# A change to a kernel

A Trainium2 kernel in Tile. Each change is traced through the code before it is run; then its result is given, and at the end why.

## The inputs

From the reference program:

~~~python
kernel_name = 'mk_macaron_d1_jaxref_r4_75b678'
_drawn_inputs = setup_inputs
def setup_inputs(seed: int=0):
    np.random.seed(seed)
    _w = jnp.asarray
    def _L0_attn_setup():
        import jax, jax.numpy as jnp
        import numpy as np
        D_MODEL = 256
        D_K = 256
        B = 4
        T = 512
        key = jax.random.key(seed)
        k_x, k_q, k_k, k_v = jax.random.split(key, 4)
        s = 1.0 / np.sqrt(D_MODEL)
        return {'x': jax.random.normal(k_x, (B, T, D_MODEL), dtype=jnp.float32), 'Wq': jax.random.normal(k_q, (D_MODEL, D_K), dtype=jnp.float32) * s, 'Wk': jax.random.normal(k_k, (D_MODEL, D_K), dtype=jnp.float32) * s, 'Wv': jax.random.normal(k_v, (D_MODEL, D_K), dtype=jnp.float32) * s}
    _L0_attn_in = _L0_attn_setup()
    def _L0_ffn_setup():
        import jax, jax.numpy as jnp
        import numpy as np
        BLOCK = 16
        _GRID = jnp.array([0.0, 0.5, 1.0, 1.5, 2.0, 3.0, 4.0, 6.0], dtype=jnp.float32)
        _MID = jnp.array([0.25, 0.75, 1.25, 1.75, 2.5, 3.5, 5.0], dtype=jnp.float32)
        def fp4_quant_dequant(x):
            shape = x.shape
            xb = x.reshape(shape[:-1] + (shape[-1] // BLOCK, BLOCK))
            scale = jnp.max(jnp.abs(xb), axis=-1, keepdims=True) / 6.0
            scale = jnp.maximum(scale, jnp.float32(1e-12))
            xn = xb / scale
            idx = jnp.searchsorted(_MID, jnp.abs(xn))
            q = _GRID[idx] * jnp.sign(xn) * scale
            return q.reshape(shape)
        def fp4_linear(x, w):
            xq = fp4_quant_dequant(x)
            wq = fp4_quant_dequant(w)
            return jnp.einsum('bsk,nk->bsn', xq, wq)
        key = jax.random.key(seed)
        k1, k2, k3, k4 = jax.random.split(key, 4)
        H, I = (256, 704)
        x = jax.random.normal(k1, (4, 1024, H), dtype=jnp.float32)
        w_gate = jax.random.normal(k2, (I, H), dtype=jnp.float32) * 0.02
        w_up = jax.random.normal(k3, (I, H), dtype=jnp.float32) * 0.02
        w_down = jax.random.normal(k4, (H, I), dtype=jnp.float32) * 0.02
        return {'x': x, 'w_gate': w_gate, 'w_up': w_up, 'w_down': w_down}
    _L0_ffn_in = _L0_ffn_setup()
    _d = {'L0_attn_x': _L0_attn_in['x'], 'L0_attn_Wq': _L0_attn_in['Wq'], 'L0_attn_Wk': _L0_attn_in['Wk'], 'L0_attn_Wv': _L0_attn_in['Wv'], 'L0_ffn_w_gate': _L0_ffn_in['w_gate'], 'L0_ffn_w_up': _L0_ffn_in['w_up'], 'L0_ffn_w_down': _L0_ffn_in['w_down']}
    _x0 = _d['L0_attn_x']
    _d['L0_attn_x'] = jax.random.normal(jax.random.fold_in(jax.random.key(seed), 1), (4, 2048, 256), dtype=_x0.dtype)
    del _x0
    return _d
def setup_inputs(seed=0):
    import zlib
    import numpy as np
    out = dict(_drawn_inputs(seed))
    spreads = {}
    factors = {}
    for name, (base, spread) in spreads.items():
        noise = np.random.default_rng([zlib.crc32(name.encode()), seed]).standard_normal(out[name].shape)
        drawn = base * np.exp(spread * noise) if base else spread * noise
        out[name] = jnp.asarray(drawn.astype(out[name].dtype))
    for name, factor in factors.items():
        out[name] = (out[name] * factor).astype(out[name].dtype)
    return out
~~~

## The kernel

This version passes the check below.

~~~python
from contextlib import ExitStack
import concourse.bass as bass
import concourse.tile as tile
from concourse import bass_isa, mybir
from concourse._compat import with_exitstack
F32 = mybir.dt.float32
F16 = mybir.dt.float16
BF16 = mybir.dt.bfloat16
I32 = mybir.dt.int32
U16 = mybir.dt.uint16
AF = mybir.ActivationFunctionType
ALU = mybir.AluOpType
AX = mybir.AxisListType
PSUM = bass.MemoryType.PSUM
P = 128
D = 256
DF = 704
BLK = 16
XB = D // BLK
HB = DF // BLK
UH = DF // 2
G = 512
TPG = G // P
PPG = G // (2 * P)
NKD = 17
PB = 8
DOWN = 2.0**-14
NUDGE = 1.0 + 3.0 * 2.0**-10
ROUND = 1.5 * 2.0**32
UPB = 1.0 + 2.0**-22
FIX = 1.0 - 2.0**-21
C6 = UPB / 6.0
CLAMP = 1e-12 * UPB
EXPO = 0x7F800000
LN2 = 0.6931471805599453
def upper(ap):
    return ap.bitcast(BF16).rearrange("p (n two) -> p n two", two=2)[:, :, 1]
@with_exitstack
def macaron(ctx: ExitStack, tc: tile.TileContext, x, wqT, wkT, wv, wgu, wdn, out):
    nc = tc.nc
    V, S, T, GP, SY = nc.vector, nc.scalar, nc.tensor, nc.gpsimd, nc.sync
    B, N, _ = x.shape
    NG = N // G
    NPR = N // (2 * P)
    const = ctx.enter_context(tc.tile_pool(name="const", bufs=1))
    wguT = const.tile([P, 2, 2, 2 * DF], F16, name="wguT")
    wdT = const.tile([P, 2, NKD, P], F16, name="wdT")
    a16 = const.tile([P, 2, 2, D], F16, name="a16")
    wv16 = const.tile([P, 2, 2, D], F16, name="wv16")
    mask = const.tile([P, P], F32, name="mask")
    mhalf = const.tile([P, 2], F32, name="mhalf")
    GP.memset(mhalf, -0.5)
    GP.memset(mask, 0.0)
    GP.affine_select(
        out=mask, in_=mask, pattern=[[-1, P]], compare_op=ALU.is_ge, fill=-3.0e38,
        base=0, channel_multiplier=1,
    )
    MX_G, MX_U, MX_D, MX_V, MX_A = range(5)
    mx = const.tile([P, 5], F32, name="mx")
    ma = const.tile([P, 5], F32, name="ma")
    eb = const.tile([P, 5], F32, name="eb")
    cw = const.tile([P, 5], F32, name="cw")
    cgu = const.tile([P, 2], F32, name="cgu")
    icu = const.tile([P, 1], F32, name="icu")
    kd = const.tile([P, 1], F32, name="kd")
    ksc = const.tile([P, 2], F32, name="ksc")
    kv = const.tile([P, 1], F32, name="kv")
    def quads(lo, hi):
        while lo < hi:
            c, p0 = divmod(lo, P)
            p1 = min(p0 + {0: 128, 32: 32, 64: 64, 96: 32}[p0], p0 + hi - lo)
            yield c, p0, p1
            lo += p1 - p0
    wp = ctx.enter_context(tc.tile_pool(name="wprep", bufs=1)) if False else None
    with tc.tile_pool(name="wprep", bufs=1) as wp, tc.tile_pool(
        name="wps", bufs=2, space=PSUM
    ) as wps:
        qt = wp.tile([P, 2, D], F32, name="qt")
        kt = wp.tile([P, 2, D], F32, name="kt")
        vt = wp.tile([P, 2, D], F32, name="vt")
        gu = wp.tile([P, 11, D], F32, name="gu")
        dn = wp.tile([P, 2, DF], F32, name="dn")
        S.dma_start(gu, wgu.rearrange("(c p) d -> p c d", p=P))
        SY.dma_start(qt, wqT.rearrange("(c p) d -> p c d", p=P))
        SY.dma_start(kt, wkT.rearrange("(c p) d -> p c d", p=P))
        S.dma_start(dn, wdn.rearrange("(c p) d -> p c d", p=P))
        SY.dma_start(vt, wv.rearrange("(c p) d -> p c d", p=P))
        at = wp.tile([P, 2, D], F32, name="at")
        for m in range(2):
            pa = wps.tile([P, D], F32, name="pa")
            for c in range(2):
                T.matmul(pa, qt[:, c, m * P : (m + 1) * P], kt[:, c, :], start=c == 0, stop=c == 1)
            S.copy(at[:, m, :], pa)
        gbm = wp.tile([P, 11, XB], F32, name="gbm")
        dbm = wp.tile([P, 2, HB], F32, name="dbm")
        V.tensor_reduce(
            gbm, gu.rearrange("p r (k b) -> p r b k", b=XB), AX.X, ALU.max, apply_absolute_value=True
        )
        V.tensor_reduce(
            dbm, dn.rearrange("p r (k b) -> p r b k", b=HB), AX.X, ALU.max, apply_absolute_value=True
        )
        rmx = wp.tile([P, 11], F32, name="rmx")
        gmx = wp.tile([P, 2, 11], F32, name="gmx")
        V.memset(gmx, 0.0)
        V.tensor_reduce(rmx, gbm, AX.X, ALU.max)
        for r0 in range(0, 2 * DF, UH):
            for c, p0, p1 in quads(r0, r0 + UH):
                V.tensor_copy(gmx[p0:p1, (r0 // UH) % 2, c : c + 1], rmx[p0:p1, c : c + 1])
        V.tensor_reduce(mx[:, 0:2], gmx, AX.X, ALU.max)
        V.tensor_reduce(mx[:, MX_D : MX_D + 1], dbm, AX.XY, ALU.max)
        V.tensor_reduce(mx[:, MX_V : MX_V + 1], vt, AX.XY, ALU.max, apply_absolute_value=True)
        V.tensor_reduce(mx[:, MX_A : MX_A + 1], at, AX.XY, ALU.max, apply_absolute_value=True)
        GP.partition_all_reduce(ma, mx, P, bass_isa.ReduceOp.max)
        V.tensor_scalar(ma[:, :MX_V], ma[:, :MX_V], 6.0 * CLAMP, None, ALU.max)
        V.tensor_scalar(ma[:, MX_V:], ma[:, MX_V:], 1e-30, None, ALU.max)
        V.tensor_scalar(eb.bitcast(I32), ma.bitcast(I32), EXPO, None, ALU.bitwise_and)
        V.tensor_scalar(cw.bitcast(I32), eb.bitcast(I32), EXPO, None, ALU.bitwise_xor)
        V.tensor_scalar(cgu, eb[:, 0:2], 2.0**-20 * FIX, None, ALU.mult)
        V.reciprocal(icu, cgu[:, 1:2])
        V.tensor_scalar(icu, icu, CLAMP, None, ALU.mult)
        V.tensor_tensor(kd, cgu[:, 1:2], eb[:, MX_D : MX_D + 1], ALU.mult)
        V.tensor_scalar(kd, kd, 2.0**-21 * FIX, None, ALU.mult)
        V.tensor_scalar(ksc[:, 0:1], eb[:, MX_A : MX_A + 1], 2.0**-21, None, ALU.mult)
        V.tensor_scalar(ksc[:, 1:2], eb[:, MX_A : MX_A + 1], -(2.0**-21), None, ALU.mult)
        V.tensor_scalar(kv, eb[:, MX_V : MX_V + 1], 2.0**-6, None, ALU.mult)
        def quantise(w, bm, rsc, nr, nb, dst):
            n = nb * BLK
            sx = wp.tile([P, nr, nb], F32, name=f"wsx{nb}")
            inv = wp.tile([P, nr, nb], F32, name=f"winv{nb}")
            f = wp.tile([P, nr, n], F16, name=f"wf{nb}")
            V.tensor_scalar(sx, bm, C6, CLAMP, ALU.mult, ALU.max)
            V.reciprocal(inv, sx)
            V.tensor_tensor(sx, sx, rsc, ALU.mult)
            V.tensor_scalar(sx, sx, 2.0**24, None, ALU.mult)
            for r in range(nr):
                bc = lambda ap: ap[:, r, None, :].to_broadcast([P, BLK, nb])
                rk = lambda ap: ap.rearrange("p (k b) -> p k b", b=nb)
                V.tensor_tensor(rk(w[:, r, :]), rk(w[:, r, :]), bc(inv), ALU.mult)
                S.activation(f[:, r, :], upper(w[:, r, :]), AF.Copy, scale=DOWN * NUDGE)
                fr = f[:, r, :].bitcast(U16)
                V.tensor_scalar(fr, fr, ROUND, ROUND, ALU.add, ALU.subtract)
                V.tensor_tensor(rk(w[:, r, :]), rk(f[:, r, :]), bc(sx), ALU.mult)
                S.copy(dst[:, r, 0, :], w[:, r, :])
                V.tensor_tensor(dst[:, r, 1, :], w[:, r, :], dst[:, r, 0, :], ALU.subtract)
        rsc = wp.tile([P, 11], F32, name="rsc")
        for r0 in range(0, 2 * DF, UH):
            for c, p0, p1 in quads(r0, r0 + UH):
                V.tensor_copy(rsc[p0:p1, c : c + 1], cw[p0:p1, (r0 // UH) % 2 : (r0 // UH) % 2 + 1])
        gn = wp.tile([P, 11, 2, D], F16, name="gn")
        quantise(gu, gbm, rsc[:, :, None].to_broadcast([P, 11, XB]), 11, XB, gn)
        for c in range(11):
            SY.dma_start_transpose(
                wguT[:, :, :, c * P : (c + 1) * P].rearrange("p a b t -> p (a b) t"),
                gn[:, c, :, :].rearrange("p a d -> p (a d)"),
            )
        dq = wp.tile([P, 2, 2, DF], F16, name="dq")
        quantise(dn, dbm, cw[:, MX_D : MX_D + 1, None].to_broadcast([P, 2, HB]), 2, HB, dq)
        tail = DF - 5 * P
        for m in range(2):
            de = wp.tile([P, 2, P], F16, name="de", bufs=2)
            for a in range(2):
                S.copy(de[:, a, :tail], dq[:, m, a, 5 * P :])
                S.copy(de[:, a, tail:], dq[:, m, a, : P - tail])
            SY.dma_start_transpose(wdT[:, m, 0:5, :], dq[:, m, 0, : 5 * P])
            SY.dma_start_transpose(wdT[:, m, 5:10, :], dq[:, m, 1, : 5 * P])
            SY.dma_start_transpose(wdT[:, m, 10:12, :], de.rearrange("p a t -> p (a t)"))
            SY.dma_start_transpose(wdT[:, m, 12:17, :], dq[:, m, 0, P - tail :])
        cw13 = wp.tile([P, 5], F32, name="cw13")
        V.tensor_scalar(cw13, cw, 2.0**12, None, ALU.mult)
        for w16, w, k in ((a16, at, MX_A), (wv16, vt, MX_V)):
            S.activation(w16[:, 0, :, :], w, AF.Copy, scale=cw13[:, k : k + 1])
            V.scalar_tensor_tensor(
                w16[:, 1, :, :], w, cw13[:, k : k + 1], w16[:, 0, :, :], ALU.mult, ALU.subtract
            )
    xp = ctx.enter_context(tc.tile_pool(name="xp", bufs=2))
    fx = ctx.enter_context(tc.tile_pool(name="fx", bufs=2))
    fh = ctx.enter_context(tc.tile_pool(name="fh", bufs=2))
    sm = ctx.enter_context(tc.tile_pool(name="sm", bufs=4))
    kvp = ctx.enter_context(tc.tile_pool(name="kvp", bufs=5))
    ap_ = ctx.enter_context(tc.tile_pool(name="ap", bufs=2))
    ps_gu = ctx.enter_context(tc.tile_pool(name="ps_gu", bufs=2, space=PSUM))
    ps_sc = ctx.enter_context(tc.tile_pool(name="ps_sc", bufs=2, space=PSUM))
    ps_o = ctx.enter_context(tc.tile_pool(name="ps_o", bufs=2, space=PSUM))
    def layernorm(xt, sums, pre):
        nm = sm.tile([P, 2], F32, name=f"{pre}nm")
        sq = sm.tile([P, 2], F32, name=f"{pre}sq")
        xc = fx.tile([P, 2, D], F32, name=f"{pre}xc")
        junk = fx.tile([P, D], BF16, name=f"{pre}junk", bufs=1)
        S.activation(nm, sums, AF.Copy, scale=-1.0 / D)
        for j in range(2):
            S.activation(xc[:, j, :], xt[:, j, :], AF.Identity, bias=nm[:, j : j + 1])
            S.activation(junk, xc[:, j, :], AF.Square, accum_out=sq[:, j : j + 1])
        ve = sm.tile([P, 2], F32, name=f"{pre}ve")
        rs = sm.tile([P, 2], F32, name=f"{pre}rs")
        r2 = sm.tile([P, 2], F32, name=f"{pre}r2")
        GP.tensor_scalar(ve, sq, 1.0 / D, 1e-5, ALU.mult, ALU.add)
        GP.tensor_tensor(rs, ve, mhalf, ALU.pow)
        GP.tensor_tensor(r2, rs, rs, ALU.mult)
        GP.tensor_tensor(r2, r2, ve, ALU.mult)
        GP.tensor_scalar(r2, r2, -0.5, 1.5, ALU.mult, ALU.add)
        GP.tensor_tensor(rs, rs, r2, ALU.mult)
        return xc, rs
    def ffn_x(xc, rs):
        bm = sm.tile([P, 2, XB], F32, name="xbm")
        V.tensor_reduce(
            bm, xc.rearrange("p j (k b) -> p j b k", b=XB), AX.X, ALU.max, apply_absolute_value=True
        )
        sx = sm.tile([P, 2, XB], F32, name="xs")
        inv = sm.tile([P, 2, XB], F32, name="xinv")
        sh = sm.tile([P, 2, XB], BF16, name="xsh")
        sl = sm.tile([P, 2, XB], F16, name="xsl")
        rb = rs[:, :, None].to_broadcast([P, 2, XB])
        V.tensor_tensor(sx, bm, rb, ALU.mult)
        V.tensor_scalar(sx, sx, C6, CLAMP, ALU.mult, ALU.max)
        V.reciprocal(inv, sx)
        V.tensor_tensor(inv, inv, rb, ALU.mult)
        S.activation(sh, sx, AF.Copy, scale=2.0**23)
        V.scalar_tensor_tensor(sl, sx, 2.0**23, sh, ALU.mult, ALU.subtract)
        xk = xc.rearrange("p j (k b) -> p j k b", b=XB)
        V.tensor_tensor(xk, xk, inv[:, :, None, :].to_broadcast([P, 2, BLK, XB]), ALU.mult)
        f = fx.tile([P, 2, D], F16, name="xf")
        fl = f.rearrange("p j d -> p (j d)")
        S.activation(fl, upper(xc.rearrange("p j d -> p (j d)")), AF.Copy, scale=DOWN * NUDGE)
        V.tensor_scalar(fl.bitcast(U16), fl.bitcast(U16), ROUND, ROUND, ALU.add, ALU.subtract)
        q = fx.tile([P, 2, 2, BLK, XB], F16, name="xq")
        gk = f.rearrange("p j (k b) -> p j k b", b=XB)
        for a, sc in ((0, sh), (1, sl)):
            V.tensor_tensor(q[:, :, a], gk, sc[:, :, None, :].to_broadcast([P, 2, BLK, XB]), ALU.mult)
        qT = fx.tile([P, 8, P], F16, name="xqT")
        SY.dma_start_transpose(qT, q.rearrange("p j h k b -> p (j h k b)"))
        return qT
    def ffn_gu(qT):
        h = fh.tile([P, 2, DF], F32, name="h")
        for j in range(2):
            for u in range(2):
                pu = ps_gu.tile([P, 2, 512], F32, name="pu")
                for s in range(2):
                    c0 = (2 * u + s) * UH
                    for c in range(2):
                        for a in range(2):
                            T.matmul(
                                pu[:, s, :UH], qT[:, 4 * j + c, :], wguT[:, a, c, c0 : c0 + UH],
                                start=c == 0 and a == 0, stop=False,
                            )
                    for c in range(2):
                        T.matmul(
                            pu[:, s, :UH], qT[:, 4 * j + 2 + c, :], wguT[:, 0, c, c0 : c0 + UH],
                            start=False, stop=c == 1,
                        )
                sg = fh.tile([P, UH], F32, name="sg")
                silu(S.activation(sg, pu[:, 0, :UH], AF.Silu, scale=cgu[:, 0:1]))
                V.tensor_tensor(h[:, j, u * UH : (u + 1) * UH], sg, pu[:, 1, :UH], ALU.mult)
        return h
    def ffn_h(h):
        bm = sm.tile([P, 2, HB], F32, name="hbm")
        sx = sm.tile([P, 2, HB], F32, name="hs")
        inv = sm.tile([P, 2, HB], F32, name="hinv")
        sh = sm.tile([P, 2, HB], BF16, name="hsh")
        sl = sm.tile([P, 2, HB], F16, name="hsl")
        mt = sm.tile([P, 1], F32, name="hmt")
        et = sm.tile([P, 1], F32, name="het")
        pt = sm.tile([P, 1], F32, name="hpt")
        V.tensor_reduce(bm, h.rearrange("p j (k b) -> p j b k", b=HB), AX.X, ALU.max, apply_absolute_value=True)
        V.tensor_scalar(sx, bm, C6, icu, ALU.mult, ALU.max, accum_out=mt)
        V.reciprocal(inv, sx)
        hk = h.rearrange("p j (k b) -> p j k b", b=HB)
        V.tensor_tensor(hk, hk, inv[:, :, None, :].to_broadcast([P, 2, BLK, HB]), ALU.mult)
        V.tensor_scalar(et.bitcast(I32), mt.bitcast(I32), EXPO, None, ALU.bitwise_and)
        V.tensor_scalar(pt.bitcast(I32), et.bitcast(I32), EXPO, None, ALU.bitwise_xor)
        S.activation(pt, pt, AF.Copy, scale=2.0**22)
        S.activation(sh, sx, AF.Copy, scale=pt)
        V.scalar_tensor_tensor(sl, sx, pt, sh, ALU.mult, ALU.subtract)
        S.activation(et, et, AF.Copy, scale=kd)
        f = fh.tile([P, 2, DF], F16, name="hf")
        fl = f.rearrange("p j n -> p (j n)")
        S.activation(fl, upper(h.rearrange("p j n -> p (j n)")), AF.Copy, scale=DOWN * NUDGE)
        V.tensor_scalar(fl.bitcast(U16), fl.bitcast(U16), ROUND, ROUND, ALU.add, ALU.subtract)
        q = fh.tile([P, 2, 2, BLK, HB], F16, name="hq")
        gk = f.rearrange("p j (k b) -> p j k b", b=HB)
        for a, sc in ((0, sh), (1, sl)):
            V.tensor_tensor(q[:, :, a], gk, sc[:, :, None, :].to_broadcast([P, 2, BLK, HB]), ALU.mult)
        hT = fh.tile([P, 2, 11, P], F16, name="hT")
        for j in range(2):
            SY.dma_start_transpose(hT[:, j, :, :], q[:, j].rearrange("p h k b -> p (h k b)"))
        return hT, et
    chunks = [(i, i) for i in range(5)] + [(i, 5 + i) for i in range(5)]
    chunks += [(5, 10), (5, 11)] + [(6 + i, 12 + i) for i in range(5)]
    def ffn_down(hT, et, xt, sums):
        for j in range(2):
            po = ps_o.tile([P, 512], F32, name="po")
            for n, (a, b) in enumerate(chunks):
                T.matmul(
                    po[:, :D].rearrange("p (m o) -> p m o", m=2), hT[:, j, a, :], wdT[:, :, b, :],
                    start=n == 0, stop=n == NKD - 1,
                )
            V.scalar_tensor_tensor(
                xt[:, j, :], po[:, :D], et, xt[:, j, :], ALU.mult, ALU.add, accum_out=sums[:, j : j + 1]
            )
    def attn_x(xc, rs, h0, xT):
        r11 = sm.tile([P, 2], F32, name="r11")
        GP.tensor_scalar(r11, rs, 2.0**11, None, ALU.mult)
        xs = fx.tile([P, 2, 2, D], F16, name="xs")
        for j in range(2):
            S.activation(xs[:, j, 0, :], xc[:, j, :], AF.Copy, scale=r11[:, j : j + 1])
            V.scalar_tensor_tensor(
                xs[:, j, 1, :], xc[:, j, :], r11[:, j : j + 1], xs[:, j, 0, :], ALU.mult, ALU.subtract
            )
            t = h0 + j
            SY.dma_start_transpose(
                xT[:, :, :, t * P : (t + 1) * P].rearrange("p a b t -> p (a b) t"),
                xs[:, j].rearrange("p a d -> p (a d)"),
            )
    def attn_vy(h0, xT, vv, y16):
        for t in range(h0, h0 + 2):
            pv = ps_o.tile([P, 512], F32, name="po")
            for n, (xh, wh) in enumerate(((0, 0), (0, 1), (1, 0))):
                for c in range(2):
                    T.matmul(
                        pv[:, :D], xT[:, xh, c, t * P : (t + 1) * P], wv16[:, wh, c, :],
                        start=n == 0 and c == 0, stop=n == 2 and c == 1,
                    )
            S.activation(vv[:, t, 0, :D], pv[:, :D], AF.Copy, scale=2.0**-18)
            V.scalar_tensor_tensor(vv[:, t, 1, :D], pv[:, :D], 2.0**-18, vv[:, t, 0, :D], ALU.mult, ALU.subtract)
        cols = slice(h0 * P, (h0 + 2) * P)
        py = ps_o.tile([P, 2, D], F32, name="po")
        for m in range(2):
            for n, (ah, xh) in enumerate(((0, 0), (0, 1), (1, 0))):
                for c in range(2):
                    T.matmul(
                        py[:, m, :], a16[:, ah, c, m * P : (m + 1) * P], xT[:, xh, c, cols],
                        start=n == 0 and c == 0, stop=n == 2 and c == 1,
                    )
        S.activation(y16[:, 0], py, AF.Copy, scale=2.0**-18)
        V.scalar_tensor_tensor(y16[:, 1], py, 2.0**-18, y16[:, 0], ALU.mult, ALU.subtract)
    def attn_scores(q, j, xts, y16):
        L = (q + 1) * P
        sc = ap_.tile([P, N], F32, name="sc")
        mc = sm.tile([P, NG + 1], F32, name="mc")
        k = 0
        for s0 in range(0, L, G):
            w = min(G, L - s0)
            ps = ps_sc.tile([P, 512], F32, name="ps")
            for n, (yh, xh) in enumerate(((0, 0), (0, 1), (1, 0))):
                for dc in range(2):
                    T.matmul(
                        ps[:, :w], y16[:, yh, dc, j * P : (j + 1) * P], xts[s0 // G][:, xh, dc, :w],
                        start=n == 0 and dc == 0, stop=n == 2 and dc == 1,
                    )
            f = w if s0 + w < L else w - P
            if f:
                V.tensor_scalar(
                    sc[:, s0 : s0 + f], ps[:, :f], 1.0, None, ALU.mult, ALU.max, accum_out=mc[:, k : k + 1]
                )
                k += 1
            if f < w:
                V.tensor_tensor_reduce(
                    sc[:, L - P : L], ps[:, f:w], mask, 1.0, -3.0e38, ALU.add, ALU.max, accum_out=mc[:, k : k + 1]
                )
                k += 1
        nb = sm.tile([P, 1], F32, name="nb")
        mr = mc[:, 0:1]
        if k > 1:
            mr = sm.tile([P, 1], F32, name="mr")
            V.tensor_reduce(mr, mc[:, :k], AX.X, ALU.max)
        V.tensor_scalar(nb, mr, ksc[:, 1:2], 15.0 * LN2, ALU.mult, ALU.add)
        return sc, nb
    def attn_exp(q, sc, nb):
        L = (q + 1) * P
        softexp(S.activation(sc[:, :L], sc[:, :L], AF.Exp, bias=nb, scale=ksc[:, 0:1]))
        pTs = []
        for s0 in range(0, L // P, PB):
            n = min(PB, L // P - s0)
            pp = ap_.tile([P, 2, PB * P], F16, name="pp", bufs=2)
            pT = ap_.tile([P, 2, PB, P], F16, name="pT", bufs=4)
            es = sc[:, s0 * P : (s0 + n) * P]
            S.copy(pp[:, 0, : n * P], es)
            V.tensor_tensor(pp[:, 1, : n * P], es, pp[:, 0, : n * P], ALU.subtract)
            if n == PB:
                SY.dma_start_transpose(pT.rearrange("p a s q -> p (a s) q"), pp.rearrange("p a s -> p (a s)"))
            else:
                for hl in range(2):
                    SY.dma_start_transpose(pT[:, hl, :n, :], pp[:, hl, : n * P])
            pTs.append(pT)
        return pTs
    def attn_pv(q, pTs, vvs, xt, sums):
        nblk = q + 1
        po = ps_o.tile([P, 512], F32, name="po")
        for s in range(nblk):
            v = vvs[s // TPG]
            pT = pTs[s // PB]
            sb = s % TPG
            i = s % PB
            T.matmul(po[:, : D + 1], pT[:, 0, i, :], v[:, sb, 0, : D + 1], start=s == 0, stop=False)
            T.matmul(po[:, :D], pT[:, 0, i, :], v[:, sb, 1, :D], start=False, stop=False)
            T.matmul(po[:, : D + 1], pT[:, 1, i, :], v[:, sb, 0, : D + 1], start=False, stop=s == nblk - 1)
        rc = sm.tile([P, 1], F32, name="rc")
        V.reciprocal(rc, po[:, D : D + 1])
        V.tensor_tensor(rc, rc, kv, ALU.mult)
        V.scalar_tensor_tensor(xt, po[:, :D], rc, xt, ALU.mult, ALU.add, accum_out=sums)
    last = {"silu": None, "exp": None}
    def nosync(ins, before):
        if before is not None:
            tc.add_manual_dep(
                ins.ins, before.ins.name,
                mybir.DependencyInfo(mybir.DependencyClass.NoSync, mybir.DependencyReason.DATA),
                reason="activation tables",
            )
    def silu(ins):
        nosync(ins, last["exp"])
        last["silu"] = ins
    def softexp(ins):
        nosync(ins, last["silu"])
        last["exp"] = ins
    prs = [(b, p) for b in range(B) for p in range(NPR)]
    nn = len(prs)
    xt, s1, s2, y16s, ln1, lna, ln2, qT1, qT2, h1, h2, hT1, hT2, scs, pTs, xts, vvs = ({} for _ in range(17))
    def rows(ap, n):
        b, p = prs[n]
        return ap[b, p * 2 * P : (p + 1) * 2 * P, :].rearrange("(j p) d -> p j d", p=P)
    def load(n):
        xt[n] = xp.tile([P, 2, D], F32, name="xt", bufs=9)
        SY.dma_start(xt[n], rows(x, n))
    def ln_first(n):
        s0 = sm.tile([P, 2], F32, name="s0")
        junk = fx.tile([P, D], BF16, name="xjunk", bufs=1)
        for j in range(2):
            S.activation(junk, xt[n][:, j, :], AF.Copy, accum_out=s0[:, j : j + 1])
        ln1[n] = layernorm(xt[n], s0, "f")
    def down1(n):
        s1[n] = sm.tile([P, 2], F32, name="s1")
        ffn_down(*hT1.pop(n), xt[n], s1[n])
    def lnattn(n):
        k = n // PPG
        if n % PPG == 0:
            xts[k] = kvp.tile([P, 2, 2, G], F16, name="xT")
            vvs[k] = kvp.tile([P, TPG, 2, D + 2], F16, name="vv")
            GP.memset(vvs[k][:, :, 0, D : D + 1], 1.0)
        attn_x(*layernorm(xt[n], s1[n], "a"), (n % PPG) * 2, xts[k])
    def vy(n):
        k = n // PPG
        y16s[n] = ap_.tile([P, 2, 2, 2 * P], F16, name="y16")
        attn_vy((n % PPG) * 2, xts[k], vvs[k], y16s[n])
    def ks(n):
        b, p = prs[n]
        return [b * NG + i for i in range(p // PPG + 1)]
    def scores(n, j):
        q = 2 * prs[n][1] + j
        scs[n, j] = attn_scores(q, j, [xts[k] for k in ks(n)], y16s[n])
    def exps(n, j):
        pTs[n, j] = attn_exp(2 * prs[n][1] + j, *scs.pop((n, j)))
    def pv(n, j):
        if j == 0:
            s2[n] = sm.tile([P, 2], F32, name="s2")
        attn_pv(2 * prs[n][1] + j, pTs.pop((n, j)), [vvs[k] for k in ks(n)], xt[n][:, j, :], s2[n][:, j : j + 1])
    def down2(n):
        s3 = sm.tile([P, 2], F32, name="s3")
        ffn_down(*hT2.pop(n), xt[n], s3)
        SY.dma_start(rows(out, n), xt[n])
    def at(n, f, *a):
        if 0 <= n < nn:
            f(n, *a)
    def x1(n):
        qT1[n] = ffn_x(*ln1.pop(n))
    def x2(n):
        qT2[n] = ffn_x(*ln2.pop(n))
    def gu1(n):
        h1[n] = ffn_gu(qT1.pop(n))
    def gu2(n):
        h2[n] = ffn_gu(qT2.pop(n))
    def hh1(n):
        hT1[n] = ffn_h(h1.pop(n))
    def hh2(n):
        hT2[n] = ffn_h(h2.pop(n))
    def lnlast(n):
        ln2[n] = layernorm(xt[n], s2[n], "g")
    for n in range(-4, nn + 4):
        at(n + 4, load)
        at(n, scores, 0)
        at(n - 2, x2)
        at(n + 3, ln_first)
        at(n + 2, gu1)
        at(n, exps, 0)
        at(n + 2, hh1)
        at(n - 1, pv, 1)
        at(n - 3, down2)
        at(n + 1, lnattn)
        at(n + 1, vy)
        at(n, scores, 1)
        at(n + 3, x1)
        at(n - 1, lnlast)
        at(n - 2, gu2)
        at(n, exps, 1)
        at(n - 2, hh2)
        at(n, pv, 0)
        at(n + 2, down1)
def _blocked(a, axis):
    import numpy as np
    a = np.moveaxis(np.asarray(a), axis, -1)
    s = a.shape
    a = a.reshape(s[:-1] + (s[-1] // BLK, BLK)).swapaxes(-1, -2).reshape(s)
    return np.ascontiguousarray(np.moveaxis(a, -1, axis))
def _unblocked(a):
    import numpy as np
    s = a.shape
    return np.ascontiguousarray(a.reshape(s[:-1] + (BLK, s[-1] // BLK)).swapaxes(-1, -2).reshape(s))
def layout(L0_attn_x, L0_attn_Wq, L0_attn_Wk, L0_attn_Wv, L0_ffn_w_gate, L0_ffn_w_up, L0_ffn_w_down):
    import numpy as np
    wg = _blocked(_blocked(L0_ffn_w_gate, 0), 1)
    wu = _blocked(_blocked(L0_ffn_w_up, 0), 1)
    return {
        "x": _blocked(L0_attn_x, 2),
        "wqT": np.ascontiguousarray(_blocked(L0_attn_Wq, 0).T),
        "wkT": np.ascontiguousarray(_blocked(L0_attn_Wk, 0).T),
        "wv": _blocked(_blocked(L0_attn_Wv, 0), 1),
        "wgu": np.concatenate([wg[:UH], wu[:UH], wg[UH:], wu[UH:]]),
        "wdn": _blocked(_blocked(L0_ffn_w_down, 0), 1),
    }
def kernel(**inputs):
    import concourse.bacc as bacc
    from concourse.bass_utils import run_bass_kernel_spmd
    arrays = layout(**inputs)
    nc = bacc.Bacc("TRN2", target_bir_lowering=False, num_devices=1)
    aps = {k: nc.dram_tensor(k, a.shape, F32, kind="ExternalInput").ap() for k, a in arrays.items()}
    out = nc.dram_tensor("out", arrays["x"].shape, F32, kind="ExternalOutput").ap()
    with tile.TileContext(nc) as tc:
        macaron(tc, out=out, **aps)
    r = run_bass_kernel_spmd(nc, [arrays], core_ids=[0])
    return _unblocked(r.results[0]["out"])
~~~

## The check

Each version is built for the chip and then run in the instruction-level simulator with its race detector on. The run must end, and the outputs must be finite and agree with the reference within bounds. A version can fail by a data race, a semaphore race, a deadlock, NaN or inf, wrong values, a read of memory that it has not written, or a refusal by the build. The simulator fills memory that was never written with NaN and refuses most reads of bytes that still belong to an earlier tile. Tile gives a tile its slot at its first write; tiles of one tag take their slots in the order in which the code first writes them, while other ready work may be reordered; a deadlock over slots is found when the kernel is built.

## Change 1, to the kernel above

~~~diff
--- before.py
+++ after.py
@@ -24,6 +24,7 @@
 PPG = G // (2 * P)
 NKD = 17
 PB = 8
+FILL = 1
 DOWN = 2.0**-14
 NUDGE = 1.0 + 3.0 * 2.0**-10
 ROUND = 1.5 * 2.0**32
@@ -71,92 +72,101 @@
             p1 = min(p0 + {0: 128, 32: 32, 64: 64, 96: 32}[p0], p0 + hi - lo)
             yield c, p0, p1
             lo += p1 - p0
-    wp = ctx.enter_context(tc.tile_pool(name="wprep", bufs=1)) if False else None
-    with tc.tile_pool(name="wprep", bufs=1) as wp, tc.tile_pool(
-        name="wps", bufs=2, space=PSUM
-    ) as wps:
-        qt = wp.tile([P, 2, D], F32, name="qt")
-        kt = wp.tile([P, 2, D], F32, name="kt")
-        vt = wp.tile([P, 2, D], F32, name="vt")
-        gu = wp.tile([P, 11, D], F32, name="gu")
-        dn = wp.tile([P, 2, DF], F32, name="dn")
-        S.dma_start(gu, wgu.rearrange("(c p) d -> p c d", p=P))
-        SY.dma_start(qt, wqT.rearrange("(c p) d -> p c d", p=P))
-        SY.dma_start(kt, wkT.rearrange("(c p) d -> p c d", p=P))
+    xp = ctx.enter_context(tc.tile_pool(name="xp", bufs=2))
+    fx = ctx.enter_context(tc.tile_pool(name="fx", bufs=2))
+    fh = ctx.enter_context(tc.tile_pool(name="fh", bufs=2))
+    sm = ctx.enter_context(tc.tile_pool(name="sm", bufs=4))
+    ps_gu = ctx.enter_context(tc.tile_pool(name="ps_gu", bufs=2, space=PSUM))
+    ps_sc = ctx.enter_context(tc.tile_pool(name="ps_sc", bufs=2, space=PSUM))
+    ps_o = ctx.enter_context(tc.tile_pool(name="ps_o", bufs=2, space=PSUM))
+    wstack = ExitStack()
+    wp = wstack.enter_context(tc.tile_pool(name="wprep", bufs=1))
+    gu = wp.tile([P, 11, D], F32, name="gu")
+    dn = wp.tile([P, 2, DF], F32, name="dn")
+    qt = wp.tile([P, 2, D], F32, name="qt")
+    kt = wp.tile([P, 2, D], F32, name="kt")
+    vt = wp.tile([P, 2, D], F32, name="vt")
+    gbm = wp.tile([P, 11, XB], F32, name="gbm")
+    dbm = wp.tile([P, 2, HB], F32, name="dbm")
+    gparts = [slice(0, 3), slice(3, 6), slice(6, 9), slice(9, 11)]
+    own = const.tile([P, 2, 11], F32, name="own")
+    GP.memset(own, 0.0)
+    for r0 in range(0, 2 * DF, UH):
+        for c, p0, p1 in quads(r0, r0 + UH):
+            GP.memset(own[p0:p1, (r0 // UH) % 2, c : c + 1], 1.0)
+    def load_weights():
+        for c in gparts:
+            S.dma_start(gu[:, c, :], wgu.rearrange("(c p) d -> p c d", p=P)[:, c, :])
         S.dma_start(dn, wdn.rearrange("(c p) d -> p c d", p=P))
-        SY.dma_start(vt, wv.rearrange("(c p) d -> p c d", p=P))
-        at = wp.tile([P, 2, D], F32, name="at")
-        for m in range(2):
-            pa = wps.tile([P, D], F32, name="pa")
-            for c in range(2):
-                T.matmul(pa, qt[:, c, m * P : (m + 1) * P], kt[:, c, :], start=c == 0, stop=c == 1)
-            S.copy(at[:, m, :], pa)
-        gbm = wp.tile([P, 11, XB], F32, name="gbm")
-        dbm = wp.tile([P, 2, HB], F32, name="dbm")
+        for t, w in ((qt, wqT), (kt, wkT), (vt, wv)):
+            S.dma_start(t, w.rearrange("(c p) d -> p c d", p=P))
+    def norms(k, floor):
+        GP.partition_all_reduce(ma[:, k], mx[:, k], P, bass_isa.ReduceOp.max)
+        V.tensor_scalar(ma[:, k], ma[:, k], floor, None, ALU.max)
+        V.tensor_scalar(eb[:, k].bitcast(I32), ma[:, k].bitcast(I32), EXPO, None, ALU.bitwise_and)
+        V.tensor_scalar(cw[:, k].bitcast(I32), eb[:, k].bitcast(I32), EXPO, None, ALU.bitwise_xor)
+    def block_max(bm, w, nb):
         V.tensor_reduce(
-            gbm, gu.rearrange("p r (k b) -> p r b k", b=XB), AX.X, ALU.max, apply_absolute_value=True
+            bm, w.rearrange("p r (k b) -> p r b k", b=nb), AX.X, ALU.max, apply_absolute_value=True
         )
-        V.tensor_reduce(
-            dbm, dn.rearrange("p r (k b) -> p r b k", b=HB), AX.X, ALU.max, apply_absolute_value=True
-        )
-        rmx = wp.tile([P, 11], F32, name="rmx")
-        gmx = wp.tile([P, 2, 11], F32, name="gmx")
-        V.memset(gmx, 0.0)
-        V.tensor_reduce(rmx, gbm, AX.X, ALU.max)
-        for r0 in range(0, 2 * DF, UH):
-            for c, p0, p1 in quads(r0, r0 + UH):
-                V.tensor_copy(gmx[p0:p1, (r0 // UH) % 2, c : c + 1], rmx[p0:p1, c : c + 1])
-        V.tensor_reduce(mx[:, 0:2], gmx, AX.X, ALU.max)
-        V.tensor_reduce(mx[:, MX_D : MX_D + 1], dbm, AX.XY, ALU.max)
-        V.tensor_reduce(mx[:, MX_V : MX_V + 1], vt, AX.XY, ALU.max, apply_absolute_value=True)
-        V.tensor_reduce(mx[:, MX_A : MX_A + 1], at, AX.XY, ALU.max, apply_absolute_value=True)
-        GP.partition_all_reduce(ma, mx, P, bass_isa.ReduceOp.max)
-        V.tensor_scalar(ma[:, :MX_V], ma[:, :MX_V], 6.0 * CLAMP, None, ALU.max)
-        V.tensor_scalar(ma[:, MX_V:], ma[:, MX_V:], 1e-30, None, ALU.max)
-        V.tensor_scalar(eb.bitcast(I32), ma.bitcast(I32), EXPO, None, ALU.bitwise_and)
-        V.tensor_scalar(cw.bitcast(I32), eb.bitcast(I32), EXPO, None, ALU.bitwise_xor)
+    def quantise(w, bm, rsc, nr, nb, parts, dst, done):
+        sx = wp.tile([P, nr, nb], F32, name=f"wsx{nb}")
+        inv = wp.tile([P, nr, nb], F32, name=f"winv{nb}")
+        f = wp.tile([P, nr, nb * BLK], F16, name=f"wf{nb}")
+        V.tensor_scalar(sx, bm, C6, CLAMP, ALU.mult, ALU.max)
+        for r in parts:
+            V.reciprocal(inv[:, r, :], sx[:, r, :])
+            n = r.stop - r.start
+            rk = lambda ap: ap[:, r, :].rearrange("p r (k b) -> p r k b", b=nb)
+            flat = lambda ap: ap[:, r, :].rearrange("p r n -> p (r n)")
+            bc = lambda ap: ap[:, r, None, :].to_broadcast([P, n, BLK, nb])
+            V.tensor_tensor(rk(w), rk(w), bc(inv), ALU.mult)
+            S.activation(flat(f), upper(flat(w)), AF.Copy, scale=DOWN * NUDGE)
+            fr = flat(f).bitcast(U16)
+            V.tensor_scalar(fr, fr, ROUND, ROUND, ALU.add, ALU.subtract)
+        V.tensor_tensor(sx, sx, rsc, ALU.mult)
+        V.tensor_scalar(sx, sx, 2.0**24, None, ALU.mult)
+        for r in parts:
+            n = r.stop - r.start
+            rk = lambda ap: ap[:, r, :].rearrange("p r (k b) -> p r k b", b=nb)
+            bc = lambda ap: ap[:, r, None, :].to_broadcast([P, n, BLK, nb])
+            V.tensor_tensor(rk(w), rk(f), bc(sx), ALU.mult)
+            S.copy(dst[:, r, 0, :], w[:, r, :])
+            V.tensor_tensor(dst[:, r, 1, :], w[:, r, :], dst[:, r, 0, :], ALU.subtract)
+            done(r)
+    def prepare_gu():
+        rmx = wp.tile([P, 2, 11], F32, name="rmx")
+        for c in gparts:
+            block_max(gbm[:, c, :], gu[:, c, :], XB)
+        V.tensor_reduce(rmx[:, 1, :], gbm, AX.X, ALU.max)
+        V.tensor_tensor(rmx[:, 0, :], rmx[:, 1, :], own[:, 0, :], ALU.mult)
+        V.tensor_tensor(rmx[:, 1, :], rmx[:, 1, :], own[:, 1, :], ALU.mult)
+        V.tensor_reduce(mx[:, 0:2], rmx, AX.X, ALU.max)
+        norms(slice(MX_G, MX_U + 1), 6.0 * CLAMP)
         V.tensor_scalar(cgu, eb[:, 0:2], 2.0**-20 * FIX, None, ALU.mult)
         V.reciprocal(icu, cgu[:, 1:2])
         V.tensor_scalar(icu, icu, CLAMP, None, ALU.mult)
+        rsc = wp.tile([P, 11], F32, name="rsc")
+        V.tensor_scalar(rsc, own[:, 1, :], cw[:, 1:2], None, ALU.mult)
+        V.scalar_tensor_tensor(rsc, own[:, 0, :], cw[:, 0:1], rsc, ALU.mult, ALU.add)
+        gn = wp.tile([P, 11, 2, D], F16, name="gn")
+        def done(r):
+            for c in range(r.start, r.stop):
+                SY.dma_start_transpose(
+                    wguT[:, :, :, c * P : (c + 1) * P].rearrange("p a b t -> p (a b) t"),
+                    gn[:, c, :, :].rearrange("p a d -> p (a d)"),
+                )
+        quantise(gu, gbm, rsc[:, :, None].to_broadcast([P, 11, XB]), 11, XB, gparts, gn, done)
+    def prepare_dn():
+        block_max(dbm, dn, HB)
+        V.tensor_reduce(mx[:, MX_D : MX_D + 1], dbm, AX.XY, ALU.max)
+        norms(slice(MX_D, MX_D + 1), 6.0 * CLAMP)
         V.tensor_tensor(kd, cgu[:, 1:2], eb[:, MX_D : MX_D + 1], ALU.mult)
         V.tensor_scalar(kd, kd, 2.0**-21 * FIX, None, ALU.mult)
-        V.tensor_scalar(ksc[:, 0:1], eb[:, MX_A : MX_A + 1], 2.0**-21, None, ALU.mult)
-        V.tensor_scalar(ksc[:, 1:2], eb[:, MX_A : MX_A + 1], -(2.0**-21), None, ALU.mult)
-        V.tensor_scalar(kv, eb[:, MX_V : MX_V + 1], 2.0**-6, None, ALU.mult)
-        def quantise(w, bm, rsc, nr, nb, dst):
-            n = nb * BLK
-            sx = wp.tile([P, nr, nb], F32, name=f"wsx{nb}")
-            inv = wp.tile([P, nr, nb], F32, name=f"winv{nb}")
-            f = wp.tile([P, nr, n], F16, name=f"wf{nb}")
-            V.tensor_scalar(sx, bm, C6, CLAMP, ALU.mult, ALU.max)
-            V.reciprocal(inv, sx)
-            V.tensor_tensor(sx, sx, rsc, ALU.mult)
-            V.tensor_scalar(sx, sx, 2.0**24, None, ALU.mult)
-            for r in range(nr):
-                bc = lambda ap: ap[:, r, None, :].to_broadcast([P, BLK, nb])
-                rk = lambda ap: ap.rearrange("p (k b) -> p k b", b=nb)
-                V.tensor_tensor(rk(w[:, r, :]), rk(w[:, r, :]), bc(inv), ALU.mult)
-                S.activation(f[:, r, :], upper(w[:, r, :]), AF.Copy, scale=DOWN * NUDGE)
-                fr = f[:, r, :].bitcast(U16)
-                V.tensor_scalar(fr, fr, ROUND, ROUND, ALU.add, ALU.subtract)
-                V.tensor_tensor(rk(w[:, r, :]), rk(f[:, r, :]), bc(sx), ALU.mult)
-                S.copy(dst[:, r, 0, :], w[:, r, :])
-                V.tensor_tensor(dst[:, r, 1, :], w[:, r, :], dst[:, r, 0, :], ALU.subtract)
-        rsc = wp.tile([P, 11], F32, name="rsc")
-        for r0 in range(0, 2 * DF, UH):
-            for c, p0, p1 in quads(r0, r0 + UH):
-                V.tensor_copy(rsc[p0:p1, c : c + 1], cw[p0:p1, (r0 // UH) % 2 : (r0 // UH) % 2 + 1])
-        gn = wp.tile([P, 11, 2, D], F16, name="gn")
-        quantise(gu, gbm, rsc[:, :, None].to_broadcast([P, 11, XB]), 11, XB, gn)
-        for c in range(11):
-            SY.dma_start_transpose(
-                wguT[:, :, :, c * P : (c + 1) * P].rearrange("p a b t -> p (a b) t"),
-                gn[:, c, :, :].rearrange("p a d -> p (a d)"),
-            )
         dq = wp.tile([P, 2, 2, DF], F16, name="dq")
-        quantise(dn, dbm, cw[:, MX_D : MX_D + 1, None].to_broadcast([P, 2, HB]), 2, HB, dq)
         tail = DF - 5 * P
-        for m in range(2):
+        def done(r):
+            m = r.start
             de = wp.tile([P, 2, P], F16, name="de", bufs=2)
             for a in range(2):
                 S.copy(de[:, a, :tail], dq[:, m, a, 5 * P :])
@@ -165,26 +175,30 @@
             SY.dma_start_transpose(wdT[:, m, 5:10, :], dq[:, m, 1, : 5 * P])
             SY.dma_start_transpose(wdT[:, m, 10:12, :], de.rearrange("p a t -> p (a t)"))
             SY.dma_start_transpose(wdT[:, m, 12:17, :], dq[:, m, 0, P - tail :])
-        cw13 = wp.tile([P, 5], F32, name="cw13")
-        V.tensor_scalar(cw13, cw, 2.0**12, None, ALU.mult)
-        for w16, w, k in ((a16, at, MX_A), (wv16, vt, MX_V)):
-            S.activation(w16[:, 0, :, :], w, AF.Copy, scale=cw13[:, k : k + 1])
-            V.scalar_tensor_tensor(
-                w16[:, 1, :, :], w, cw13[:, k : k + 1], w16[:, 0, :, :], ALU.mult, ALU.subtract
-            )
-    xp = ctx.enter_context(tc.tile_pool(name="xp", bufs=2))
-    fx = ctx.enter_context(tc.tile_pool(name="fx", bufs=2))
-    fh = ctx.enter_context(tc.tile_pool(name="fh", bufs=2))
-    sm = ctx.enter_context(tc.tile_pool(name="sm", bufs=4))
-    kvp = ctx.enter_context(tc.tile_pool(name="kvp", bufs=5))
-    ap_ = ctx.enter_context(tc.tile_pool(name="ap", bufs=2))
-    ps_gu = ctx.enter_context(tc.tile_pool(name="ps_gu", bufs=2, space=PSUM))
-    ps_sc = ctx.enter_context(tc.tile_pool(name="ps_sc", bufs=2, space=PSUM))
-    ps_o = ctx.enter_context(tc.tile_pool(name="ps_o", bufs=2, space=PSUM))
+        rsc = cw[:, MX_D : MX_D + 1, None].to_broadcast([P, 2, HB])
+        quantise(dn, dbm, rsc, 2, HB, [slice(0, 1), slice(1, 2)], dq, done)
+    def prepare_attn():
+        at = wp.tile([P, 2, D], F32, name="at")
+        for m in range(2):
+            pa = ps_o.tile([P, 512], F32, name="po")
+            for c in range(2):
+                T.matmul(pa[:, :D], qt[:, c, m * P : (m + 1) * P], kt[:, c, :], start=c == 0, stop=c == 1)
+            S.copy(at[:, m, :], pa[:, :D])
+        V.tensor_reduce(mx[:, MX_V : MX_V + 1], vt, AX.XY, ALU.max, apply_absolute_value=True)
+        V.tensor_reduce(mx[:, MX_A : MX_A + 1], at, AX.XY, ALU.max, apply_absolute_value=True)
+        norms(slice(MX_V, MX_A + 1), 1e-30)
+        V.tensor_scalar(ksc[:, 0:1], eb[:, MX_A : MX_A + 1], 2.0**-21, None, ALU.mult)
+        V.tensor_scalar(ksc[:, 1:2], eb[:, MX_A : MX_A + 1], -(2.0**-21), None, ALU.mult)
+        V.tensor_scalar(kv, eb[:, MX_V : MX_V + 1], 2.0**-6, None, ALU.mult)
+        c13 = wp.tile([P, 2], F32, name="c13")
+        V.tensor_scalar(c13, cw[:, MX_V : MX_A + 1], 2.0**12, None, ALU.mult)
+        for w16, w, k in ((wv16, vt, 0), (a16, at, 1)):
+            S.activation(w16[:, 0, :, :], w, AF.Copy, scale=c13[:, k : k + 1])
+            V.scalar_tensor_tensor(w16[:, 1, :, :], w, c13[:, k : k + 1], w16[:, 0, :, :], ALU.mult, ALU.subtract)
     def layernorm(xt, sums, pre):
         nm = sm.tile([P, 2], F32, name=f"{pre}nm")
         sq = sm.tile([P, 2], F32, name=f"{pre}sq")
-        xc = fx.tile([P, 2, D], F32, name=f"{pre}xc")
+        xc = fx.tile([P, 2, D], F32, name="xc", bufs=4)
         junk = fx.tile([P, D], BF16, name=f"{pre}junk", bufs=1)
         S.activation(nm, sums, AF.Copy, scale=-1.0 / D)
         for j in range(2):
@@ -222,7 +236,7 @@
         fl = f.rearrange("p j d -> p (j d)")
         S.activation(fl, upper(xc.rearrange("p j d -> p (j d)")), AF.Copy, scale=DOWN * NUDGE)
         V.tensor_scalar(fl.bitcast(U16), fl.bitcast(U16), ROUND, ROUND, ALU.add, ALU.subtract)
-        q = fx.tile([P, 2, 2, BLK, XB], F16, name="xq")
+        q = fx.tile([P, 2, 2, BLK, XB], F16, name="xq", bufs=1)
         gk = f.rearrange("p j (k b) -> p j k b", b=XB)
         for a, sc in ((0, sh), (1, sl)):
             V.tensor_tensor(q[:, :, a], gk, sc[:, :, None, :].to_broadcast([P, 2, BLK, XB]), ALU.mult)
@@ -271,11 +285,11 @@
         S.activation(sh, sx, AF.Copy, scale=pt)
         V.scalar_tensor_tensor(sl, sx, pt, sh, ALU.mult, ALU.subtract)
         S.activation(et, et, AF.Copy, scale=kd)
-        f = fh.tile([P, 2, DF], F16, name="hf")
+        f = fh.tile([P, 2, DF], F16, name="hf", bufs=1)
         fl = f.rearrange("p j n -> p (j n)")
         S.activation(fl, upper(h.rearrange("p j n -> p (j n)")), AF.Copy, scale=DOWN * NUDGE)
         V.tensor_scalar(fl.bitcast(U16), fl.bitcast(U16), ROUND, ROUND, ALU.add, ALU.subtract)
-        q = fh.tile([P, 2, 2, BLK, HB], F16, name="hq")
+        q = fh.tile([P, 2, 2, BLK, HB], F16, name="hq", bufs=1)
         gk = f.rearrange("p j (k b) -> p j k b", b=HB)
         for a, sc in ((0, sh), (1, sl)):
             V.tensor_tensor(q[:, :, a], gk, sc[:, :, None, :].to_broadcast([P, 2, BLK, HB]), ALU.mult)
@@ -299,7 +313,7 @@
     def attn_x(xc, rs, h0, xT):
         r11 = sm.tile([P, 2], F32, name="r11")
         GP.tensor_scalar(r11, rs, 2.0**11, None, ALU.mult)
-        xs = fx.tile([P, 2, 2, D], F16, name="xs")
+        xs = fx.tile([P, 2, 2, D], F16, name="xs", bufs=1)
         for j in range(2):
             S.activation(xs[:, j, 0, :], xc[:, j, :], AF.Copy, scale=r11[:, j : j + 1])
             V.scalar_tensor_tensor(
@@ -418,7 +432,7 @@
         b, p = prs[n]
         return ap[b, p * 2 * P : (p + 1) * 2 * P, :].rearrange("(j p) d -> p j d", p=P)
     def load(n):
-        xt[n] = xp.tile([P, 2, D], F32, name="xt", bufs=9)
+        xt[n] = xp.tile([P, 2, D], F32, name="xt", bufs=12)
         SY.dma_start(xt[n], rows(x, n))
     def ln_first(n):
         s0 = sm.tile([P, 2], F32, name="s0")
@@ -473,26 +487,49 @@
         hT2[n] = ffn_h(h2.pop(n))
     def lnlast(n):
         ln2[n] = layernorm(xt[n], s2[n], "g")
-    for n in range(-4, nn + 4):
-        at(n + 4, load)
+    f1 = iter(range(nn))
+    def f1_step():
+        m = next(f1, None)
+        if m is None:
+            return
+        at(m + 2, load)
+        at(m + 1, ln_first)
+        gu1(m)
+        hh1(m)
+        at(m - 1, down1)
+        at(m + 1, x1)
+        if m == nn - 1:
+            down1(m)
+    load(0)
+    load_weights()
+    load(1)
+    ln_first(0)
+    x1(0)
+    prepare_gu()
+    f1_step()
+    prepare_dn()
+    f1_step()
+    prepare_attn()
+    wstack.close()
+    kvp = ctx.enter_context(tc.tile_pool(name="kvp", bufs=5))
+    ap_ = ctx.enter_context(tc.tile_pool(name="ap", bufs=2))
+    for n in range(-1, nn + 4):
         at(n, scores, 0)
         at(n - 2, x2)
-        at(n + 3, ln_first)
-        at(n + 2, gu1)
+        f1_step()
         at(n, exps, 0)
-        at(n + 2, hh1)
         at(n - 1, pv, 1)
         at(n - 3, down2)
         at(n + 1, lnattn)
         at(n + 1, vy)
         at(n, scores, 1)
-        at(n + 3, x1)
         at(n - 1, lnlast)
         at(n - 2, gu2)
+        if n < FILL:
+            f1_step()
         at(n, exps, 1)
         at(n - 2, hh2)
         at(n, pv, 0)
-        at(n + 2, down1)
 def _blocked(a, axis):
     import numpy as np
     a = np.moveaxis(np.asarray(a), axis, -1)
@@ -522,7 +559,7 @@
     nc = bacc.Bacc("TRN2", target_bir_lowering=False, num_devices=1)
     aps = {k: nc.dram_tensor(k, a.shape, F32, kind="ExternalInput").ap() for k, a in arrays.items()}
     out = nc.dram_tensor("out", arrays["x"].shape, F32, kind="ExternalOutput").ap()
-    with tile.TileContext(nc) as tc:
+    with tile.TileContext(nc, schedule_with_timeline_sim=True) as tc:
         macaron(tc, out=out, **aps)
     r = run_bass_kernel_spmd(nc, [arrays], core_ids=[0])
     return _unblocked(r.results[0]["out"])
~~~

### Trace

1. Hunks in order.
   - `FILL = 1` is a new constant.
   - Pools `xp`, `fx`, `fh`, `sm`, `ps_gu`, `ps_sc` and `ps_o` now open before `wprep`, which lives on `wstack`. `wps` is gone.
   - The weight preparation becomes `load_weights`, `norms`, `block_max`, `quantise`, `prepare_gu`, `prepare_dn` and `prepare_attn`. A constant mask `own` replaces the partition-sliced copies.
   - `xc` becomes one tag of 4 slots. `xq`, `hf`, `hq` and `xs` drop to 1 slot. `xt` rises to 12.
   - The first FFN moves into `f1_step`, driven by an iterator. Two steps run among the preparation calls, one in each trip, and one extra while `n < FILL`.
   - `kvp` and `ap_` open after `wstack.close()`.
   - `TileContext` gets `schedule_with_timeline_sim=True`.

2. PSUM. `ps_gu` has two `pu` tiles of [2, 512] fp32, so 4 banks. `ps_sc` has 2 and `ps_o` has 2. The sum is 8 banks, which the Trainium skill's PSUM page gives as the whole memory. `pa` uses tag `po` at [P, 512], one bank, and is drained by `S.copy(at[:, m, :], pa[:, :D])`. This fits.

3. SBUF, bytes per partition. const is about 24,992 (`wguT` 11264, `wdT` 8704, `a16` and `wv16` 4096, `mask` 512, small tiles). `xp` is 12 × 2048 = 24576. `fx` is 20480, `fh` 33792, and `sm` about 11264. Together that is about 115,100. `wprep` adds about 54,800, giving 169,900. After the close, `kvp` adds 5 × 8224 = 41120 and `ap` 45056, giving about 201,300. The usable space is about 208 KiB, so the margin is about 11 KiB and space is not the problem.

4. `own`. Row blocks of 352 start at (c, p) = (0,0), (2,96), (5,64), (8,32). `quads` gives starts 0, 32, 64 and 96 with lengths that stay in range. `(r0 // UH) % 2` is 0, 1, 0, 1, which matches `wg[:UH], wu[:UH], wg[UH:], wu[UH:]`. The base memset to 0.0 precedes the ones. The products with `rmx` then hold nonnegative maxima or 0, and `rsc` gets exactly one of `cw[:, 0:1]` and `cw[:, 1:2]`, both finite. The values equal the old ones.

5. `quantise`. Does any part use `sx` after it has been scaled? The first loop takes `V.reciprocal(inv[:, r, :], sx[:, r, :])` before `V.tensor_tensor(sx, sx, rsc, ALU.mult)`, and the second loop reads only the scaled `sx`. Lambdas are used within their own trip, so `r` and `n` are the current ones. `[P, n, BLK, nb]` agrees with the `rk` views. The arithmetic is unchanged.

6. `f1_step` schedule by hand, with nn = 4 × 8 = 32. Before the loop m = 0 and 1. Trip n = -1 does m = 2 and 3, n = 0 does 4 and 5, n = 1 does 6, and later trips do n + 5.
   - `s1`: at trip n ≥ 1, `down1(n+4)` writes while s1[n+1] to s1[n+3] are still wanted by `lnattn`. That makes 4 live in 4 slots.
   - `xt`: `load(n+7)` runs while xt[n-3] waits for `down2`. That makes 11 live in 12.
   - `s1[0]`: `down1(0)` is in step m = 1, before `lnattn(0)` in trip -1.
   - The last step, m = 31, calls `down1(30)` and then `down1(31)`.

7. `hT` has 2 slots. At `hh1(m)`, hT1[m-1] is live (`at(m - 1, down1)` follows) and so is hT2[n-3] (`down2` follows). Is that a cycle? The new hT1[m] waits for a release. `down1(m-1)` reads hT1[m-1], writes `po` in tag order after earlier `po` tiles, and needs nothing that follows hT1[m]. Other ready work may be reordered, so it can go ahead and release the slot. This costs time and forms no cycle.

8. `xqT` has 2 slots. At x2 the live tiles are qT1[m] and qT2[n-2]. `gu1(m)` frees one before `x1(m+1)` writes. `xc` with 4 slots never holds more than three.

9. Constants against their first readers, following the new call order: `load(0)`, `load_weights()`, `load(1)`, `ln_first(0)`, `x1(0)`, `prepare_gu()`, `f1_step()`, `prepare_dn()`, `f1_step()`, `prepare_attn()`.
   - `ln_first` and `x1` need only `mhalf`, which is set by memset.
   - `gu1(0)` reads `wguT` and `cgu`, both written in `prepare_gu`.
   - `hh1(0)` calls `ffn_h`. It reads `icu`, written in `prepare_gu`. It also runs `S.activation(et, et, AF.Copy, scale=kd)`.
   - Who writes `kd`? Only `V.tensor_tensor(kd, cgu[:, 1:2], eb[:, MX_D : MX_D + 1], ALU.mult)` and the following `V.tensor_scalar(kd, kd, ...)`, both in `prepare_dn`.

10. Is `prepare_dn` called before that read? The first `f1_step()` has m = 0 and calls `hh1(0)` unconditionally. `prepare_dn()` is the next line. So in program order the read of `kd` for tile pair 0 precedes every write of `kd`. Tile derives dependencies from the traced order, so the later writes can only be ordered after the read, never before it. No memset covers `kd`; the memsets in const touch `mhalf`, `mask` and `own`. In the passing code, `kd` was written in the preparation before the loop.

11. Can the read be harmless? `scale=kd` is a [P, 1] pointer operand, so the activation reads the four bytes on every partition. They were never written, and the simulator holds NaN there. `et` for n = 0 would become NaN, and `down1(0)` multiplies `po` by it into `xt[0]`, so the damage would reach the output.

12. Neighbouring case: `wdT` is first read in `down1(0)`, inside step m = 1, after `prepare_dn`. `a16`, `wv16`, `ksc` and `kv` are first read in the loop, after `prepare_attn`. Only `kd` is early.

13. Weighing. The `hT` pressure only delays. The `kd` read is certain on every schedule and comes in the first FFN step. The forecast is a read of memory never written, at `scale=kd` in `hh1(0)`. NaN in the output would be the consequence if the read itself were let through.

Verdict before the run: it reads memory that it has not written, or goes out of bounds (chance of passing: 3 in 100).

### Result

The version read memory that it had not written, or went out of bounds.

~~~text
RuntimeError: Attempt to read data for sbuf tensor kd_75 (id: 18) accessed memory that's uninitialized
~~~

## Why change 1 failed

Another version passed the same check. Against the failing version:

~~~diff
--- before.py
+++ after.py
@@ -94,12 +94,13 @@
     for r0 in range(0, 2 * DF, UH):
         for c, p0, p1 in quads(r0, r0 + UH):
             GP.memset(own[p0:p1, (r0 // UH) % 2, c : c + 1], 1.0)
-    def load_weights():
+    def load_gu():
         for c in gparts:
-            S.dma_start(gu[:, c, :], wgu.rearrange("(c p) d -> p c d", p=P)[:, c, :])
-        S.dma_start(dn, wdn.rearrange("(c p) d -> p c d", p=P))
+            SY.dma_start(gu[:, c, :], wgu.rearrange("(c p) d -> p c d", p=P)[:, c, :])
+    def load_rest():
+        SY.dma_start(dn, wdn.rearrange("(c p) d -> p c d", p=P))
         for t, w in ((qt, wqT), (kt, wkT), (vt, wv)):
-            S.dma_start(t, w.rearrange("(c p) d -> p c d", p=P))
+            SY.dma_start(t, w.rearrange("(c p) d -> p c d", p=P))
     def norms(k, floor):
         GP.partition_all_reduce(ma[:, k], mx[:, k], P, bass_isa.ReduceOp.max)
         V.tensor_scalar(ma[:, k], ma[:, k], floor, None, ALU.max)
@@ -132,8 +133,9 @@
             bc = lambda ap: ap[:, r, None, :].to_broadcast([P, n, BLK, nb])
             V.tensor_tensor(rk(w), rk(f), bc(sx), ALU.mult)
             S.copy(dst[:, r, 0, :], w[:, r, :])
-            V.tensor_tensor(dst[:, r, 1, :], w[:, r, :], dst[:, r, 0, :], ALU.subtract)
+            ins = V.tensor_tensor(dst[:, r, 1, :], w[:, r, :], dst[:, r, 0, :], ALU.subtract)
             done(r)
+        return ins
     def prepare_gu():
         rmx = wp.tile([P, 2, 11], F32, name="rmx")
         for c in gparts:
@@ -156,7 +158,7 @@
                     wguT[:, :, :, c * P : (c + 1) * P].rearrange("p a b t -> p (a b) t"),
                     gn[:, c, :, :].rearrange("p a d -> p (a d)"),
                 )
-        quantise(gu, gbm, rsc[:, :, None].to_broadcast([P, 11, XB]), 11, XB, gparts, gn, done)
+        return quantise(gu, gbm, rsc[:, :, None].to_broadcast([P, 11, XB]), 11, XB, gparts, gn, done)
     def prepare_dn():
         block_max(dbm, dn, HB)
         V.tensor_reduce(mx[:, MX_D : MX_D + 1], dbm, AX.XY, ALU.max)
@@ -501,15 +503,21 @@
         if m == nn - 1:
             down1(m)
     load(0)
-    load_weights()
+    load_gu()
     load(1)
+    load_rest()
     ln_first(0)
     x1(0)
-    prepare_gu()
-    f1_step()
-    prepare_dn()
-    f1_step()
-    prepare_attn()
+    with tc.issue_after(prepare_gu().ins):
+        next(f1)
+        load(2)
+        ln_first(1)
+        gu1(0)
+        x1(1)
+        prepare_dn()
+        hh1(0)
+        f1_step()
+        prepare_attn()
     wstack.close()
     kvp = ctx.enter_context(tc.tile_pool(name="kvp", bufs=5))
     ap_ = ctx.enter_context(tc.tile_pool(name="ap", bufs=2))
~~~

`kd` is written only in `prepare_dn`, by `V.tensor_tensor(kd, cgu[:, 1:2], ...)` and the scaling after it. The failing version calls `prepare_gu()`, `f1_step()`, `prepare_dn()`. The first `f1_step()` takes m = 0 and calls `hh1(0)`, so `ffn_h` traces `S.activation(et, et, AF.Copy, scale=kd)` before any write of `kd`. Tile orders accesses by their traced order, so the later write can only wait behind this read. No memset covers `kd`. The message names `kd_75` as uninitialized. It does not print the reading instruction, but this is the only read that comes early.

The deciding rule, that here `kd` must be written before `scale=kd` reads it, comes from the message; the order comes from the code.

The repair unrolls step 0 as `next(f1)`, `load(2)`, `ln_first(1)`, `gu1(0)`, `x1(1)`, then `prepare_dn()`, then `hh1(0)`. Both writes of `kd` now precede the read, which is a cure. The `issue_after` block and the split loads are not what removes the fault. The original kernel finished all preparation before its loop.

A chip would be harmed too, though not run: `et` for pair 0 would be scaled by whatever bytes lay in SBUF, and `ffn_down` multiplies `po` by it into `xt`.

The trace in hindsight. Steps 9 to 11 decided it: they listed the constants against their first readers in call order, and found `kd` read in `hh1(0)` one call before `prepare_dn()`. The cause matches the message.

One count, in step 6, is false at the last step. The other recounted sums agree: `fx` 20480, `fh` 33792, `kvp` 41120, `ap` 45056, eleven live `xt` in 12 slots, and four `s1` in 4 before the last step.

Step 6 missed that step: m = 31 falls in trip n = 26, where `down1(30)` and `down1(31)` both come before `lnattn(27)`. So s1[27] to s1[31] are five tiles for 4 slots. `lnattn(27)` needs nothing that `down1(31)` writes, so it can go ahead and free a slot; the passing version has the same order, and its pass shows no cycle.

The passing version keeps the loop, the pools and the two `hT` slots. Its pass therefore settles the doubts over space in step 3 and over the `hT` wait in step 7. Step 7 leaned on Tile reordering ready work. Step 12's claim that only `kd` is early fits that pass, since the repair moves no other constant's writer ahead of a reader.

To carry over. When a preparation block is split and pipeline steps are placed between its parts, list every constant that each step reads, small scale factors included, and find its writer in an earlier call.
